# A change to a kernel

A Trainium2 kernel in raw Bass. Each change is traced through the code before it is run; then its result is given, and at the end why.

## The inputs

The reference program's inputs, by name, type and shape:

~~~text
L0_attn_x: float32 [2, 2048, 128]
L0_attn_Wq: float32 [128, 128]
L0_attn_Wk: float32 [128, 128]
L0_attn_Wv: float32 [128, 128]
L0_attn_Wo: float32 [128, 128]
L0_attn_Wf: float32 [16, 128]
L0_attn_delta: float32 [16]
L0_attn_norm_weight: float32 [128]
L0_ffn_Wr: float32 [8, 128]
L0_ffn_W1: float32 [8, 512, 128]
L0_ffn_W2: float32 [8, 128, 512]
L0_ffn_W3: float32 [8, 512, 128]
~~~

## The kernel

This version passes the check below. Parts that the changes do not touch are left out, as marked.

~~~python
from contextlib import ExitStack
import numpy as np
import concourse.bass as bass
from concourse import mybir
F32 = mybir.dt.float32
F16 = mybir.dt.float16
BF16 = mybir.dt.bfloat16
I32 = mybir.dt.int32
ALU = mybir.AluOpType
ACT = mybir.ActivationFunctionType
AX_X = mybir.AxisListType.X
P = 128
BATCH, SEQ, D = 2, 2048, 128
TOK = BATCH * SEQ
NCH = TOK // P
CPB = NCH // BATCH
H, HD = 16, 8
SUB = 64
NS = P // SUB
E, FF = 8, 512
FB = FF // P
R = E - 1
GRP = 4
NGRP = NCH // GRP
BW = 2 * P
BT = BW // P
N0 = TOK // BW
NBLK = N0 + R - 1
NTILE = NBLK * BT
ROW = D + 2
LN_EPS, RMS_EPS = 1e-5, 1e-6
WS = 64.0
HQ, QR = 4, P // 4
BIG = -1.0e30
DROWS = 3 * H + 3 * NS + SUB
NLB, NSEL = 3 * H, 3 * NS
CG = P // H
COLS = {}
# ... lines 39 to 44 left out
NCONST = _at
NKEPT = COLS["hsel"][1]
def head_of(row):
    return row // HD
# ... lines 49 to 53 left out
    def put(name, v):
        a, b = COLS[name]
        c[:, a:b] = v
# ... lines 57 to 83 left out
    def bits(a):
        return (np.ascontiguousarray(a).view(np.uint32) >> 16).astype(np.uint16)
    return bits(left), bits(right.reshape(DROWS, H * SUB))
def build(nc, x, wqkv, wo, wrf, delta, nw, w13, w2, const, dleft, dright, out,
          k_scr, lb_scr, elb_scr, xsort):
    dleft, dright = dleft.bitcast(BF16), dright.bitcast(BF16)
    with ExitStack() as ctx:
        def sb(name, shape, dt=F32):
            return ctx.enter_context(nc.sbuf_tensor(name, shape, dt))
        def sem(name):
            return ctx.enter_context(nc.semaphore(name))
        def wait(eng, s, value):
            if isinstance(value, int) and value <= 0:
                return
            eng.wait_ge(s, value)
        def at(eng, value):
            return value if isinstance(value, int) else eng.snap(value)
        def loop(eng, count, body, peel=1, start=0):
            for i in range(start, start + peel):
                body(i)
            if start + peel < count:
                with eng.Fori(start + peel, count) as i:
                    body(i)
        class Region:
            def __init__(self, name, kib):
                self.tensor, self.at, self.size = sb(name, [P, kib * 256]), 0, kib * 256
# ... lines 110 to 124 left out
            def again(self, at=0):
                self.at = at
        PS = ctx.enter_context(nc.psum_tensor("PS", [P, 8, 512], F32))
# ... lines 128 to 132 left out
        xh = sb("xh", [P, TOK], F16)
        xl = sb("xl", [P, TOK], F16)
        sdec = sb("sdec", [P, NCH, H])
        dec = sb("dec", [P, NCH * NS])
# ... lines 137 to 151 left out
        wqh = sb("wqh", [P, 3 * D], F16)
        wql = sb("wql", [P, 3 * D], F16)
        W = Region("W", 32)
# ... lines 155 to 173 left out
        F = Region("F", 16)
# ... lines 175 to 179 left out
        Z = Region("Z", 48)
        qT = Z.take([P, TOK])
        k2 = Z.take([P, NCH, D])
        v_sb = Z.take([P, NCH, D])
        Z.again()
        w2_sb = Z.take([P, E, FB, D])
        def cc(name):
            a, b = COLS[name]
            return kept_cst[:, a:b] if b <= NKEPT else early_cst[:, a - NKEPT:b - NKEPT]
        C = Region("C", 42)
# ... lines 190 to 205 left out
        lbT = C.take([P, NCH // CG * P])
# ... lines 207 to 217 left out
        state = C.take([P, 2, NS, D])
        um = C.take([P, 2, NS, D])
        def v_of(rows_, b):
            return vblk[rows_, b].rearrange("p q (h y) -> p q h y", y=QR + HD)[:, :, :, 0:HD]
# ... lines 222 to 224 left out
            def __missing__(self, name):
                self[name] = sem(name)
                return self[name]
        S = Sems()
        NCONSTDMA = 2
        NLBDMA = 3
        NPIECE = 4 * NGRP
        NHALF = 2 * E
        lg = PS[:, 2:4, :].rearrange("p b (c n) -> p (b c) n", n=2 * 512 // NCH)
        rank_ps = PS[:, 2, 0:NCH * R].rearrange("p (c e) -> p c e", e=R)
        ntok_ps = PS[:, 2, NCH * R:2 * NCH * R].rearrange("p (c e) -> p e c", e=R)
        def chunk(i, b, k=0):
            return ((b - k) % 2) * CPB + i + (b - k) // 2
        EARLY = 0
        def piece_bank(i):
            return 3 + (i + 1) % 5
        def piece_of(g, t):
            return NGRP + 3 * g + t
        def half_of(n, first):
            return n - first if 0 <= n - first < NHALF else None
        block = ctx.enter_context(nc.Block())
        @block.sync
        def _(sp):
            for g in range(NGRP):
# ... lines 249 to 254 left out
            def load_w(e):
                sp.dma_start(wstage[:, e % 4, :, :], w13[:, e:e + 1].rearrange("p o w f -> p (o w) f")
                             ).then_inc(S[f"stage_in{e % 4}"], 16)
            sp.wait_ge(S["xl_ready"], 4)
            for b in range(2):
                sp.dma_start(dR[0:NLB, b, :], dright[0:NLB, :]).then_inc(S["dstat_in"], 16)
# ... lines 261 to 266 left out
            def store_keys(g):
                v = g % 4
                sp.wait_ge(S["drained"], piece_of(g, 1) + 1)
                sp.dma_start(k_scr[g * GRP:(g + 1) * GRP].rearrange("c p i -> p c i"),
                             kT[:, v, :].rearrange("p (c i) -> p c i", i=P)).then_inc(S[f"k_out{v}"], 16)
            def load_keys(cs, b):
                sp.dma_start(k_now[:, b, :], k_scr[bass.ds(cs, 1)].rearrange("o p i -> p (o i)")
                             ).then_inc(S[f"k_in{b}"], 16)
            def load_exponents(cs, b):
                for s in range(NS):
                    sp.dma_start(dR[NLB + 3 * s:NLB + 3 * s + 3, b, :].rearrange("p (h i) -> p h i", i=SUB),
                                 lb_scr[:, bass.ds(cs, 1), :, s * SUB:(s + 1) * SUB].rearrange("p o h i -> p (o h) i")
                                 ).then_inc(S[f"dr_in{b}"], 16)
            def load_growth(cs, b):
                sp.dma_start(elb_now[:, b, :], elb_scr[cs].unsqueeze(1).broadcast_to([H, HD, P])
                             ).then_inc(S[f"elb_in{b}"], 16)
            def store_exponents(p):
                sp.wait_ge(S["lb_parts"], p + 1)
                sp.dma_start(lb_scr[p].rearrange("(g c) h t -> (c h) g t", c=CG),
                             lbS[:, p, :].rearrange("p (g t) -> p g t", t=P)).then_inc(S["lb_moved"], 16)
            def load_exponent_rows():
                sp.wait_ge(S["lb_moved"], 16 * NLBDMA)
                for p in range(3):
                    sp.dma_start(dL[p * H:(p + 1) * H], lb_scr[p].rearrange("c h t -> h c t")).then_inc(S["dl_in"], 16)
# ... lines 291 to 323 left out
            def load_rows(i):
                for u in range(2):
                    n = 2 * i + u
                    slots = bass.ds(at(sp, n * BW), BW)
                    wait(sp, S["xs_ps"], n - 1)
                    wait(sp, S["id_copied"], n - 1)
                    sp.dma_start(xrow[:, u], xsort[slots, :].rearrange("(t p) r -> p t r", p=P)
                                 ).then_inc(S[f"xrow_in{u}"], 16)
# ... lines 332 to 344 left out
        def _(pool):
# ... lines 346 to 352 left out
            def scatter(n):
                b, c = n % 2, chunk(n // 2, n % 2)
                wait(pool, S[f"scattered{b}"], 16 * (n // 2))
                pool.indirect_dma_start(xsort, bass.IndirectOffsetOnAxis(ap=slot_i[:, c:c + 1], axis=0),
                                        rows[:, c, :], None).then_inc(S[f"scattered{b}"], 16)
            def low(i):
                for u in range(2):
                    g = 2 * i + u
                    cols = bass.ds(g * GRP * P, GRP * P)
                    pool.wait_ge(S["xnT_sb"], g + 1)
                    pool.wait_ge(S["xh_ready"], g + 1)
                    pool.tensor_tensor(xl[:, cols], xnT[:, u, :], xh[:, cols], ALU.subtract).then_inc(S["xl_ready"], 1)
            low(0)
            pool.dma_start(xsort.rearrange("(p n) r -> p n r", n=NTILE), zero).then_inc(S["init_out"], 16)
            for i in range(1, NGRP // 2):
                low(i)
            pool.wait_ge(S["lbT_sb"], 1)
            rest = lbT
            for p in range(3):
                pool.tensor_copy(lbS[:, p, :], rest).then_inc(S["lb_parts"], 1)
                if p < 2:
                    pool.wait_ge(S["lb_parts"], p + 1)
                    pool.tensor_tensor(lb_sb, rest, lbS[:, p, :], ALU.subtract).then_inc(S["lb_rest"], 1)
                    pool.wait_ge(S["lb_rest"], p + 1)
                    rest = lb_sb
            pool.wait_ge(S["init_out"], 16)
            pool.memset(vblk, 0.0).then_inc(S["blocks_zero"], 1)
            pool.wait_ge(S["blocks_zero"], 1)
            pool.wait_ge(S["slots"], 1)
            for n in range(EARLY):
                scatter(n)
            pool.wait_ge(S["ident_in"], 16)
            pool.wait_ge(S["drained"], NPIECE)
            pool.wait_ge(S["sdec"], 1)
            def grown_queries(n):
                b, c = n % 2, chunk(n // 2, n % 2)
                wait(pool, S["pe_i"], n - 1)
                pool.wait_ge(S[f"elb_in{b}"], 16 * (n // 2) + 16)
                pool.tensor_tensor(q_dec[:, b, :], qT[:, c * P:(c + 1) * P], elb_now[:, b, :], ALU.mult
                                   ).then_inc(S["pool_qd"], 1)
            for n in range(NCH):
                b, c = n % 2, chunk(n // 2, n % 2)
                wait(pool, S["pe_a"], n - 1)
                pool.tensor_tensor(qblk[:, b], qT[:, c * P:(c + 1) * P].unsqueeze(1).broadcast_to([P, HQ, P]),
                                   cc("hsel").unsqueeze(2).broadcast_to([P, HQ, P]), ALU.mult).then_inc(S["pool_qb"], 1)
                wait(pool, S["pe_u"], n - 1)
                pool.tensor_tensor(kd[:, b, :].rearrange("p (h d) -> p h d", d=HD),
                                   k2[:, c, :].rearrange("p (h d) -> p h d", d=HD),
                                   sdec[:, c, :].unsqueeze(2).broadcast_to([P, H, HD]), ALU.mult
                                   ).then_inc(S["pool_kd"], 1)
                wait(pool, S["pe_av"], n - 1)
                pool.tensor_copy(v_of(slice(0, P), b), v_sb[:, c, :].rearrange("p (q h e) -> p q h e", q=HQ, h=HQ)
                                 ).then_inc(S["pool_v"], 1)
# ... lines 406 to 409 left out
            pool.wait_ge(S["act_attn"], NCH)
            pool.tensor_scalar(ssq, rows[:, :, D], 1.0 / D, RMS_EPS, ALU.mult, ALU.add).then_inc(S["ms"], 1)
            pool.wait_ge(S["ms"], 1)
            pool.tensor_tensor(rstd, ssq, minus_half.broadcast_to([P, NCH]), ALU.pow).then_inc(S["rms"], 1)
# ... lines 414 to 429 left out
        def _(act):
# ... lines 431 to 433 left out
            def deviation(g):
                gs = slice(g * GRP, (g + 1) * GRP)
                act.wait_ge(S["ln_aggr"], g + 1)
                act.activation(sdv[:, gs], mean_var[:, g % 2, :, 1], ACT.Sqrt, bias=eps_ln).then_inc(S["ln_sd"], 1)
            deviation(0)
            for g in range(NGRP):
# ... lines 440 to 447 left out
                if g == 4:
                    act.wait_ge(S["weights_in"], 16 * 3)
                    act.activation(wqh[:], wraw.rearrange("p w d -> p (w d)"), ACT.Copy, scale=WS).then_inc(S["wq_hi"], 1)
            act.activation(ssq[:, 0:1], one, ACT.Exp)
            def values(g):
                act.wait_ge(S["piece"], g + 1)
                act.activation(v_sb[:, g * GRP:(g + 1) * GRP, :].rearrange("p c d -> p (c d)"), PS[:, piece_bank(g), :],
                               ACT.Copy, scale=1.0 / WS).then_inc(S["drained"], 1)
            def queries_keys(g):
                v = g % 4
                for t, dst in enumerate((qT[:, g * GRP * P:(g + 1) * GRP * P], kT[:, v, :],
                                         k2[:, g * GRP:(g + 1) * GRP, :].rearrange("p c d -> p (c d)"))):
                    i = piece_of(g, t)
                    act.wait_ge(S["piece"], i + 1)
                    if t == 1:
                        wait(act, S[f"k_out{v}"], 16 * (g // 4))
                    act.activation(dst, PS[:, piece_bank(i), :], ACT.Silu, scale=1.0 / WS).then_inc(S["drained"], 1)
            for g in range(4):
                values(g)
            act.wait_ge(S["forget_abs"], 1)
            act.activation(ze, ze, ACT.Exp).then_inc(S["forget_exp"], 1)
            act.wait_ge(S["router_in"], 1)
            act.activation(rexp, rl, ACT.Exp).then_inc(S["router_exp"], 1)
            values(4)
            values(5)
            act.wait_ge(S["forget_exp"], 1)
            act.activation(ze, ze, ACT.Ln, bias=one).then_inc(S["forget_ln"], 1)
            values(6)
            values(7)
            act.wait_ge(S["cum_ps"], 1)
            act.activation(lb_sb, PS[:, 0, :], ACT.Copy).then_inc(S["lb_sb"], 1)
            act.wait_ge(S["xl_ready"], NGRP)
            act.wait_ge(S["init_out"], 16)
            queries_keys(0)
            act.wait_ge(S["lbT_ps"], 1)
            act.activation(lbT, PS[:, 0, :], ACT.Copy).then_inc(S["lbT_sb"], 1)
            for g in range(1, NGRP):
                queries_keys(g)
            act.wait_ge(S["tot_in"], 1)
            act.wait_ge(S["lb_rest"], 1)
            act.wait_ge(S["lbT_sb"], 1)
            act.activation(lbT, lbT, ACT.Exp).then_inc(S["elb_exp"], 1)
            act.wait_ge(S["suffix_ps"], 1)
            act.activation(sdec[:].rearrange("p c h -> p (c h)"), PS[:, 1, :], ACT.Exp).then_inc(S["sdec"], 1)
            act.wait_ge(S["tot_ps"], 1)
            act.activation(dec[:], PS[:, 0, 0:NCH * NS], ACT.Exp).then_inc(S["dec"], 1)
            def high_w(n):
                j = half_of(n, 2)
                if j is not None:
                    e, w = divmod(j, 2)
                    act.wait_ge(S[f"stage_in{e % 4}"], 16 * (e // 4) + 16)
                    act.activation(w13h[:, e, w, 0, :], wstage[:, e % 4, w, :], ACT.Copy, scale=WS).then_inc(S["w_hi"], 1)
            def attend(i):
                for b in range(2):
                    n = 2 * i + b
                    known = isinstance(n, int)
                    def has(k):
                        return not known or 0 <= n - k < NCH
                    def decays(half):
                        act.wait_ge(S["pe_d"], 2 * n + half + 1)
                        wait(act, S["dve_p"], 2 * n + half - 1)
                        act.activation(ebuf[:, half, :], PS[:, 0, :], ACT.Exp).then_inc(S["act_e"], 1)
                    if has(2):
                        act.wait_ge(S["pe_av"], n - 1)
                        wait(act, S["pe_w"], n - 3)
                        act.activation(oT[:, b, :].rearrange("p (s i) -> p s i", s=NS), PS[:, 5:7, 0:SUB], ACT.Copy
                                       ).then_inc(S["act_ot"], 1)
                    if has(0):
                        decays(0)
                    if has(2):
                        act.wait_ge(S["act_ot"], n - 1)
                        wait(act, S["pe_ss"], n - 3)
                        act.activation(squares[:, b, :], oT[:, b, :], ACT.Square).then_inc(S["act_sq"], 1)
                    if has(0):
                        decays(1)
                    if has(2):
                        act.wait_ge(S["pe_ss"], n - 1)
                        act.wait_ge(S[f"scattered{b}"], 16 * (i - 1) + 16)
                        act.activation(rows[:, bass.ds(chunk(i, b, 2), 1), 0:D + 1].rearrange("p o d -> p (o d)"),
                                       PS[:, 7, 0:D + 1], ACT.Copy).then_inc(S["act_attn"], 1)
                    high_w(n)
            act.wait_ge(S["lb_moved"], 16 * NLBDMA)
            for v in range(4):
                act.wait_ge(S[f"k_out{v}"], 16 * (NGRP // 4))
            act.wait_ge(S["slots"], 1)
            act.wait_ge(S["blocks_known"], 1)
            def sorted_hi(n, u):
                act.wait_ge(S["xs_ps"], n + 1)
                if not (isinstance(n, int) and n < 2):
                    act.wait_ge(S["f_b"], 2 * (N0 + n) - 2)
                wait(act, S["xs_lo"], n - 1)
                act.activation(xsh[:, u, :], PS[:, u, 0:BW], ACT.Copy).then_inc(S["xs_hi"], 1)
            for i in range(CPB + 1):
                attend(i)
            def silu_of(n):
                for half in range(2):
                    act.wait_ge(S["f_a"], 2 * n + half + 1)
                    wait(act, S["f_h"], 2 * n + half - 1)
                    act.activation(silu[:, half, :], PS[:, 2 + 4 * half, :], ACT.Silu, scale=1.0 / WS
                                   ).then_inc(S["f_silu"], 1)
            def y_copy(n, u, turn):
                act.wait_ge(S["f_y"], N0 + n + 1)
                wait(act, S[f"y_out{u}"], 16 * BT * turn)
                act.wait_ge(S["id_copied"], n + 1)
                for t in range(BT):
                    act.activation(ysb[:, u, t, :], PS[:, 4 + u, t * D:(t + 1) * D], ACT.Copy,
                                   scale=gate_sb[:, bass.ds(n * BT + t, 1)]).then_inc(S["y_sb"], 1)
            def first_expert(i):
                for v in range(2):
                    silu_of(2 * i + v)
            def routed(i):
                for v in range(2):
                    n, u = 2 * i + 1 + v, (1 + v) % 2
                    sorted_hi(n + 1, 1 - u)
                    silu_of(N0 + n)
                    y_copy(n - 1, 1 - u, i)
# ... lines 564 to 575 left out
        def _(dve):
            count = {}
            def link(ins, name):
                count[name] = count.get(name, 0) + 1
                ins.then_inc(S[name], 1)
                dve.wait_ge(S[name], count[name])
# ... lines 582 to 598 left out
            def low_w(n):
                j = half_of(n, 3)
                if j is not None:
                    e, w = divmod(j, 2)
                    dve.wait_ge(S["w_hi"], j + 1)
                    dve.scalar_tensor_tensor(w13h[:, e, w, 1, :], wstage[:, e % 4, w, :], WS, w13h[:, e, w, 0, :],
                                             ALU.mult, ALU.subtract).then_inc(S["w_lo"], 1)
            statistics(0)
            for g in range(NGRP):
# ... lines 608 to 619 left out
                if g == 5:
                    dve.wait_ge(S["wq_hi"], 1)
                    dve.wait_ge(S["weights_in"], 16 * 3)
                    dve.scalar_tensor_tensor(wql[:], wraw.rearrange("p w d -> p (w d)"), WS, wqh[:],
                                             ALU.mult, ALU.subtract).then_inc(S["wq_lo"], 1)
                    dve.tensor_scalar(wo_sb[:], wo_raw, nw_sb[:, 0:1], None, ALU.mult).then_inc(S["wo_ready"], 1)
            dve.wait_ge(S["logits_ready"], NGRP)
            dve.wait_ge(S["const_in"], 16 * NCONSTDMA)
            link(dve.tensor_tensor(zf, lg[:, :, E:E + H],
                                   delta_sb[:].unsqueeze(1).broadcast_to([P, NCH, H]), ALU.add), "forget")
            link(dve.tensor_scalar(zm, zf, 0.0, None, ALU.min), "forget")
            dve.scalar_tensor_tensor(ze, zm, 2.0, zf, ALU.mult, ALU.subtract).then_inc(S["forget_abs"], 1)
            link(dve.tensor_copy(rl, lg[:, :, 0:E]), "router")
            link(dve.tensor_reduce(rmax, rl, AX_X, ALU.max), "router")
# ... lines 634 to 643 left out
            link(dve.reciprocal(den, den2), "router")
            dve.scalar_tensor_tensor(g0, rexp[:, :, 0], 1.0 / WS, den, ALU.mult, ALU.mult).then_inc(S["gates"], 1)
            dve.scalar_tensor_tensor(rows[:, :, D + 1], ptop, 1.0 / WS, den, ALU.mult, ALU.mult).then_inc(S["gates"], 1)
            link(dve.tensor_tensor(eq, eq, cc("order").unsqueeze(1).broadcast_to([P, NCH, R]), ALU.mult), "router")
            link(dve.tensor_reduce(oscore, eq, AX_X, ALU.max), "router")
            dve.tensor_tensor(oh, eq, oscore.unsqueeze(2).broadcast_to([P, NCH, R]), ALU.is_equal).then_inc(S["onehot"], 1)
            dve.wait_ge(S["rank_ps"], 1)
            link(dve.tensor_copy(tt, ntok_ps), "router")
            link(dve.tensor_tensor_scan(incl.rearrange("p e c -> p (e c)"), cc("scan0"),
                                        tt.rearrange("p e c -> p (e c)"), 0.0, ALU.mult, ALU.add), "router")
            link(dve.tensor_tensor(off, incl[:, :, NCH - 1:NCH].broadcast_to([P, R, NCH]),
                                   cc("fill").unsqueeze(1).broadcast_to([P, R, NCH]), ALU.is_gt), "router")
            link(dve.tensor_reduce(nblk[:, 0, :], off, AX_X, ALU.add), "router")
# ... lines 657 to 667 left out
            link(dve.tensor_reduce(bsum, bcmp, AX_X, ALU.add), "router")
            dve.tensor_scalar(expert[:], bsum, 1.0, None, ALU.add).then_inc(S["blocks_known"], 1)
            dve.wait_ge(S["lbT_sb"], 1)
            dve.tensor_tensor(tot.rearrange("p (g c s) -> p g c s", c=CG, s=NS),
                              lbT.rearrange("p (g s i) -> p g s i", s=NS, i=SUB)[:, :, :, SUB - 1].unsqueeze(2)
                              .broadcast_to([P, NCH // CG, CG, NS]),
                              cc("cmask").unsqueeze(1).unsqueeze(3).broadcast_to([P, NCH // CG, CG, NS]),
                              ALU.mult).then_inc(S["tot_in"], 1)
            dve.wait_ge(S["gates"], 2)
            dve.wait_ge(S["ident_in"], 16)
            dve.wait_ge(S["init_out"], 16)
            link(dve.memset(state[:, :, 0, :], 0.0), "state_zero")
            dve.wait_ge(S["dec"], 1)
            for v in range(4):
                dve.wait_ge(S[f"k_out{v}"], 16 * (NGRP // 4))
            def attend(i):
                for b in range(2):
                    n, c = 2 * i + b, chunk(i, b)
                    known = isinstance(n, int)
                    def has(k):
                        return not known or 0 <= n - k < NCH
                    def scores(half):
                        dve.wait_ge(S["act_e"], 2 * n + half + 1)
                        dve.wait_ge(S["pe_a"], n + 1)
                        wait(dve, S["pe_av"], n - 1)
                        dve.tensor_tensor(pbuf[:, b, half * 512:(half + 1) * 512].rearrange("p (q x) -> p q x", q=2),
                                          ebuf[:, half, :].rearrange("p (q x) -> p q x", q=2),
                                          PS[:, 1 + 2 * half:3 + 2 * half, 0:HQ * SUB], ALU.mult
                                          ).then_inc(S["dve_p"], 1)
                    if has(0):
                        low_w(n)
                        dve.wait_ge(S["pe_u"], n + 1)
                        wait(dve, S["dve_s0"], n - 1)
                        dve.tensor_tensor(um[:, b].rearrange("p s (h e) -> p s h e", e=HD),
                                          PS[:, 5:7, P:2 * P].rearrange("p s (h e) -> p s h e", e=HD),
                                          cc("hmask").unsqueeze(1).unsqueeze(3).broadcast_to([P, NS, H, HD]),
                                          ALU.mult).then_inc(S["dve_um"], 1)
                        scores(0)
                        scores(1)
                        dve.wait_ge(S["dve_um"], n + 1)
                        wait(dve, S["pe_i"], n - 1)
                        dve.scalar_tensor_tensor(state[:, b, 1, :], state[:, b, 0, :], dec[:, bass.ds(c * NS, 1)],
                                                 um[:, b, 0, :], ALU.mult, ALU.add).then_inc(S["dve_s1"], 1)
                    if has(1):
                        u, cu = 1 - b, chunk(i, b, 1)
                        dve.wait_ge(S["pe_i"], n)
                        dve.wait_ge(S["dve_s1"], n)
                        dve.scalar_tensor_tensor(state[:, u, 0, :], state[:, u, 1, :], dec[:, bass.ds(cu * NS + 1, 1)],
                                                 um[:, u, 1, :], ALU.mult, ALU.add).then_inc(S["dve_s0"], 1)
            for i in range(CPB):
                attend(i)
            def sorted_lo(n, u, turn):
                dve.wait_ge(S[f"xrow_in{u}"], 16 * turn + 16)
                dve.tensor_copy(gate_sb[:, bass.ds(n * BT, BT)], xrow[:, u, :, D + 1])
                dve.tensor_copy(ids[:, bass.ds(n * BT, BT)], xrow[:, u, :, D].bitcast(I32)).then_inc(S["id_copied"], 1)
                dve.wait_ge(S["xs_hi"], n + 1)
                if not (isinstance(n, int) and n < 2):
                    dve.wait_ge(S["f_b"], 2 * (N0 + n) - 2)
                dve.tensor_tensor(xsl[:, u, :], PS[:, u, 0:BW], xsh[:, u, :], ALU.subtract).then_inc(S["xs_lo"], 1)
            def hidden(n, u):
                wait(dve, S["f_y"], n - 1)
                for half in range(2):
                    dve.wait_ge(S["f_silu"], 2 * n + half + 1)
                    dve.wait_ge(S["f_b"], 2 * n + half + 1)
                    dve.tensor_tensor(hid[:, u, 2 * half:2 * half + 2, :].rearrange("p f t -> p (f t)"),
                                      silu[:, half, :], PS[:, 3 + 4 * half, :], ALU.mult).then_inc(S["f_h"], 1)
            def add_first(n, u):
                dve.wait_ge(S["f_y"], n + 1)
                for t in range(BT):
                    cx = bass.ds(n * BT + t, 1)
                    dve.wait_ge(S["x_done"], n * BT + t + 1)
                    x_rows = x_sb[:, cx, :].rearrange("p o d -> p (o d)")
                    dve.scalar_tensor_tensor(x_rows, PS[:, 4 + u, t * D:(t + 1) * D], g0[:, cx], x_rows,
                                             ALU.mult, ALU.add).then_inc(S["dve_y"], 1)
            def first_expert(i):
                for v in range(2):
                    n, u = 2 * i + 1 + v, (1 + v) % 2
                    hidden(n, u)
                    add_first(n - 1, 1 - u)
            def routed(i):
                for v in range(2):
                    n, u = 2 * i + 1 + v, (1 + v) % 2
                    sorted_lo(n + 1, 1 - u, i + 1)
                    hidden(N0 + n, u)
# ... lines 752 to 763 left out
        def _(pe):
            def mm(out_, lhsT, rhs, start=True, stop=True):
                return pe.matmul(out_, lhsT, rhs, start=start, stop=stop)
            def split_product(out_, a_hi, a_lo, b_hi, b_lo):
                mm(out_, a_hi, b_hi, True, False)
                mm(out_, a_hi, b_lo, False, False)
                return mm(out_, a_lo, b_hi, False, True)
            pe.wait_ge(S["ident_in"], 16)
            for g in range(NGRP):
# ... lines 773 to 775 left out
                for j in range(GRP):
                    last = pe.transpose(PS[:, u, j * P:(j + 1) * P], rows[:, g * GRP + j, 0:D], cc("ident"))
                last.then_inc(S["xnT_ps"], 1)
                pe.wait_ge(S["xnT_sb"], g + 1)
                pe.wait_ge(S["wrf_in"], 16)
                for j in range(GRP):
                    last = mm(lg[:, g * GRP + j, 0:E + H], xnT[:, u, j * P:(j + 1) * P], wrf_sb[:])
                last.then_inc(S["logits_ready"], 1)
            def project(i):
                bank = piece_bank(i)
                if i == NGRP // 2:
                    pe.wait_ge(S["router_in"], 1)
                wait(pe, S["drained"], i - 4)
                g, t = (i, 2) if i < NGRP else divmod(i - NGRP, 3)
                if i < NGRP or t < 2:
                    pe.wait_ge(S["xl_ready"], g + 1)
                if i >= NGRP and t < 2:
                    w, cols = slice(t * D, (t + 1) * D), slice(g * GRP * P, (g + 1) * GRP * P)
                    last = split_product(PS[:, bank, :], wqh[:, w], wql[:, w], xh[:, cols], xl[:, cols])
                else:
                    w = slice(2 * D, 3 * D) if i < NGRP else slice(D, 2 * D)
                    for j in range(GRP):
                        tok = slice((g * GRP + j) * P, (g * GRP + j + 1) * P)
                        last = split_product(PS[:, bank, j * D:(j + 1) * D], xh[:, tok], xl[:, tok], wqh[:, w], wql[:, w])
                last.then_inc(S["piece"], 1)
            pe.wait_ge(S["wq_lo"], 1)
            pe.wait_ge(S["xh_ready"], NGRP)
            for i in range(10):
                project(i)
            pe.wait_ge(S["lf_ready"], 1)
            pe.wait_ge(S["const_in"], 16 * NCONSTDMA)
            mm(PS[:, 0, :], cc("cum"), lf).then_inc(S["cum_ps"], 1)
            mm(PS[:, 1, :], cc("suffix"), lf).then_inc(S["suffix_ps"], 1)
            project(10)
            pe.wait_ge(S["lb_sb"], 1)
            for g in range(NCH // CG):
                last = pe.transpose(PS[:, 0, g * P:(g + 1) * P], lb_sb[:, g * P:(g + 1) * P], cc("ident"))
            last.then_inc(S["lbT_ps"], 1)
            pe.wait_ge(S["onehot"], 1)
            flat = oh.rearrange("p c e -> p (c e)")
            mm(PS[:, 2, 0:NCH * R], cc("rank"), flat)
            mm(PS[:, 2, NCH * R:2 * NCH * R], cc("ones"), flat).then_inc(S["rank_ps"], 1)
            for i in range(11, 26):
                project(i)
            pe.wait_ge(S["tot_in"], 1)
            mm(PS[:, 0, 0:NCH * NS], cc("expand"), tot).then_inc(S["tot_ps"], 1)
            for i in range(26, NPIECE):
                project(i)
            def up(e, w, bank, hi, lo, blocks):
                for k, f in enumerate(blocks):
                    cols = slice(f * P, (f + 1) * P)
                    wt = [w13h[:, bass.ds(e, 1), w, part, cols].rearrange("p o f -> p (o f)") for part in range(2)]
                    last = split_product(PS[:, bank, k * BW:(k + 1) * BW], wt[0], wt[1], hi, lo)
                return last
            pe.wait_ge(S["drained"], NPIECE)
            pe.wait_ge(S["sdec"], 1)
            pe.wait_ge(S["dec"], 1)
            pe.wait_ge(S["slots"], 1)
            pe.wait_ge(S["dstat_in"], 16 * 5)
            pe.wait_ge(S["dl_in"], 16 * 3)
            pe.wait_ge(S["w2_first_in"], 16)
            pe.wait_ge(S["wo_ready"], 1)
            pe.wait_ge(S["state_zero"], 1)
            def step(i, b):
                n = 2 * i + b
                known = isinstance(n, int)
                def has(k):
                    return not known or 0 <= n - k < NCH
                u = 1 - b
                def exponents(half, ahead=0):
                    to, turn = (b + ahead) % 2, i + (b + ahead) // 2
                    pe.wait_ge(S[f"dr_in{to}"], 16 * NS * turn + 16 * NS)
                    wait(pe, S["act_e"], 2 * n + 2 * ahead + half)
                    mm(PS[:, 0, :], dL[:, bass.ds(chunk(i, b, -ahead), 1), :].rearrange("p o t -> p (o t)"),
                       dR[:, to, half * 512:(half + 1) * 512]).then_inc(S["pe_d"], 1)
                if known and n == 0:
                    exponents(0)
                if has(0):
                    pe.wait_ge(S["pool_qb"], n + 1)
                    pe.wait_ge(S[f"k_in{b}"], 16 * i + 16)
                    wait(pe, S["dve_p"], 2 * n)
                    for q in range(HQ):
                        rq = slice(q * QR, (q + 1) * QR)
                        for s in range(NS):
                            tok = slice(s * SUB, (s + 1) * SUB)
                            last = mm(PS[tok, 1 + q, 0:HQ * SUB].rearrange("p (h i) -> p h i", i=SUB),
                                      k_now[rq, b, tok], qblk[rq, b, :, tok])
                    last.then_inc(S["pe_a"], 1)
                    pe.wait_ge(S["pool_kd"], n + 1)
                    pe.wait_ge(S["pool_v"], n + 1)
                    wait(pe, S["act_ot"], n - 1)
                    for s in range(NS):
                        tok = slice(s * SUB, (s + 1) * SUB)
                        last = mm(PS[:, 5 + s, P:2 * P].rearrange("p (q h e) -> p q h e", q=HQ, h=HQ),
                                  kd[tok, b, :], v_of(tok, b))
                    last.then_inc(S["pe_u"], 1)
                    exponents(1)
                if has(2):
# ... lines 874 to 878 left out
                if has(1):
                    wait(pe, S["act_ot"], n - 1)
                    pe.wait_ge(S["dve_um"], min(n + 1, NCH) if known else n + 1)
                    pe.wait_ge(S["dve_s1"], n)
                    wait(pe, S["dve_s0"], n - 2)
                    pe.wait_ge(S["pool_qd"], n)
                    pe.wait_ge(S["dve_p"], 2 * n)
                    for s in range(NS):
                        tok = slice(s * SUB, (s + 1) * SUB)
                        last = mm(PS[:, 5 + s, 0:SUB], state[:, u, s, :], q_dec[:, u, tok], True, False)
                    last.then_inc(S["pe_i"], 1)
                    for k in range(HQ):
                        for q in range(HQ):
# ... lines 892 to 900 left out
            def attend(i):
                for b in range(2):
                    step(i, b)
            def turn_rows(n, u, turn):
                pe.wait_ge(S[f"xrow_in{u}"], 16 * turn + 16)
                wait(pe, S["xs_lo"], n - 1)
                for t in range(BT):
                    last = pe.transpose(PS[:, u, t * P:(t + 1) * P], xrow[:, u, t, 0:D], cc("ident"))
                last.then_inc(S["xs_ps"], 1)
            UNROLL = 10
            block_expert = [pe.alloc_register(f"block_expert{k}") for k in range(UNROLL + 1)]
            def experts_of(n, count):
                pe.load(block_expert[:count], expert[0:1, bass.ds(n, count)])
                return [pe.snap(reg, min_val=1, max_val=E - 1) for reg in block_expert[:count]]
            def up_half(n, e, half, hi, lo):
                wait(pe, S["f_silu"], 2 * n + half - 1)
                wait(pe, S["f_h"], 2 * n + half - 1)
                for w in range(2):
                    up(e, w, 2 + 4 * half + w, hi, lo, (2 * half, 2 * half + 1)).then_inc(S["f_" + "ab"[w]], 1)
            def up_first(n, half):
                tok = bass.ds(n * BW, BW)
                up_half(n, 0, half, xh[:, tok], xl[:, tok])
            def up_routed(n, u, e, half):
                pe.wait_ge(S["xs_hi"], n + 1)
                pe.wait_ge(S["xs_lo"], n + 1)
                up_half(N0 + n, e, half, xsh[:, u, :], xsl[:, u, :])
            def down(n, u, weights):
                pe.wait_ge(S["f_h"], 2 * n + 2)
                for t in range(BT):
                    for f in range(FB):
                        last = mm(PS[:, 4 + u, t * D:(t + 1) * D], hid[:, u, f, t * P:(t + 1) * P], weights[:, f, :],
                                  f == 0, f == FB - 1)
                last.then_inc(S["f_y"], 1)
            def down_first(n, u):
                wait(pe, S["dve_y"], BT * n - BT)
                down(n, u, w2_first[:])
            def down_routed(n, u, e):
                if isinstance(n, int) and n < 2:
                    pe.wait_ge(S["dve_y"], BT * (N0 + n) - BT)
                else:
                    pe.wait_ge(S["y_sb"], BT * n - BT)
                down(N0 + n, u, w2_sb[:, bass.ds(e, 1)].rearrange("p o f d -> p (o f) d"))
            def attend_four(j):
                for k in range(4):
                    attend(4 * j + k)
            loop(pe, CPB // 4 - 1, attend_four)
            attend_four(CPB // 4 - 1)
            pe.wait_ge(S["act_e"], 2 * NCH)
            pe.wait_ge(S["dve_p"], 2 * NCH)
            pe.wait_ge(S["w_lo"], NHALF)
            step(CPB, 0)
            up_first(0, 0)
            step(CPB, 1)
            pe.wait_ge(S["act_attn"], NCH)
            up_first(0, 1)
            def first_expert(i):
                for v in range(2):
                    n, u = 2 * i + 1 + v, (1 + v) % 2
                    up_first(n, 0)
                    up_first(n, 1)
                    down_first(n - 1, 1 - u)
# ... lines 962 to 972 left out
            def routed(i):
                for v in range(UNROLL):
                    n, u = UNROLL * i + 1 + v, (1 + v) % 2
                    turn_rows(n + 1, 1 - u, UNROLL // 2 * i + (v + 2) // 2)
                    if v == 0:
                        e = experts_of(UNROLL * i, UNROLL + 1)
                    up_routed(n, u, e[v + 1], 0)
                    up_routed(n, u, e[v + 1], 1)
                    down_routed(n - 1, 1 - u, e[v])
# ... lines 982 to 988 left out
def kernel(L0_attn_x, L0_attn_Wq, L0_attn_Wk, L0_attn_Wv, L0_attn_Wo, L0_attn_Wf, L0_attn_delta,
# ... lines 990 to 1008 left out
    args = [nc.dram_tensor(n, a.shape, mybir.dt.from_np(a.dtype), kind="ExternalInput").ap() for n, a in arrays.items()]
    args.append(nc.dram_tensor("out", (TOK + NBLK * BW, D), F32, kind="ExternalOutput").ap())
    for n, shape, dt in (("k_scr", (NCH, P, P), F32), ("lb_scr", (3, NCH, H, P), BF16),
                         ("elb_scr", (NCH, H, P), F32),
                         ("xsort", (NBLK * BW, ROW), F32)):
        args.append(nc.dram_tensor(n, shape, dt, kind="Internal").ap())
# ... lines 1015 to 1018 left out
~~~

## The check

Each version is built for the chip and then run in the instruction-level simulator with its race detector on. The run must end, and the outputs must be finite and agree with the reference within bounds. A version can fail by a data race, a semaphore race, a deadlock, NaN or inf, wrong values, a read of memory that it has not written, or a refusal by the build. The simulator fills memory that was never written with NaN and refuses most reads of bytes that still belong to an earlier tile. The race detector takes semaphore waits and drains, with what follows from them, as order. Queue order serves between TensorE's matmuls and transposes, except in the row-tile case below; on another engine it does not order a compute instruction's write after an earlier compute instruction's read, whatever the distance. It also counts as data races, when nothing orders them, two engines on one PSUM bank and 32-partition quadrant, reads included; two matmuls from different row tiles of one tiling mode into one bank and quadrant; and two Pool instructions in which different Q7 cores both read or both write the same 16 partitions, the cores being counted from each operand's start partition. A wait on an engine's compute instruction covers its earlier compute instructions. Most reads of SBUF or PSUM bytes last written under another tensor's name are refused, padding included.

## Change 1, to the kernel above

~~~diff
--- before.py
+++ after.py
@@ -228,7 +228,8 @@
         S = Sems()
         NCONSTDMA = 2
         NLBDMA = 3
-        NPIECE = 4 * NGRP
+        NEARLY = 6
+        NPIECE = NEARLY + 3 * NGRP
         NHALF = 2 * E
         lg = PS[:, 2:4, :].rearrange("p b (c n) -> p (b c) n", n=2 * 512 // NCH)
         rank_ps = PS[:, 2, 0:NCH * R].rearrange("p (c e) -> p c e", e=R)
@@ -239,7 +240,9 @@
         def piece_bank(i):
             return 3 + (i + 1) % 5
         def piece_of(g, t):
-            return NGRP + 3 * g + t
+            return NEARLY + 3 * g + t
+        def late_bank(g):
+            return (7, 5)[g - NEARLY]
         def half_of(n, first):
             return n - first if 0 <= n - first < NHALF else None
         block = ctx.enter_context(nc.Block())
@@ -382,8 +385,6 @@
             for n in range(EARLY):
                 scatter(n)
             pool.wait_ge(S["ident_in"], 16)
-            pool.wait_ge(S["drained"], NPIECE)
-            pool.wait_ge(S["sdec"], 1)
             def grown_queries(n):
                 b, c = n % 2, chunk(n // 2, n % 2)
                 wait(pool, S["pe_i"], n - 1)
@@ -392,10 +393,16 @@
                                    ).then_inc(S["pool_qd"], 1)
             for n in range(NCH):
                 b, c = n % 2, chunk(n // 2, n % 2)
+                if n < 3:
+                    pool.wait_ge(S["drained"], (piece_of(0, 2) + 1, piece_of(NGRP // 2, 2) + 1, NPIECE)[n])
+                if n == 3:
+                    pool.wait_ge(S["late_v"], NGRP - NEARLY)
                 wait(pool, S["pe_a"], n - 1)
                 pool.tensor_tensor(qblk[:, b], qT[:, c * P:(c + 1) * P].unsqueeze(1).broadcast_to([P, HQ, P]),
                                    cc("hsel").unsqueeze(2).broadcast_to([P, HQ, P]), ALU.mult).then_inc(S["pool_qb"], 1)
                 wait(pool, S["pe_u"], n - 1)
+                if n == 0:
+                    pool.wait_ge(S["sdec"], 1)
                 pool.tensor_tensor(kd[:, b, :].rearrange("p (h d) -> p h d", d=HD),
                                    k2[:, c, :].rearrange("p (h d) -> p h d", d=HD),
                                    sdec[:, c, :].unsqueeze(2).broadcast_to([P, H, HD]), ALU.mult
@@ -472,8 +479,6 @@
             values(5)
             act.wait_ge(S["forget_exp"], 1)
             act.activation(ze, ze, ACT.Ln, bias=one).then_inc(S["forget_ln"], 1)
-            values(6)
-            values(7)
             act.wait_ge(S["cum_ps"], 1)
             act.activation(lb_sb, PS[:, 0, :], ACT.Copy).then_inc(S["lb_sb"], 1)
             act.wait_ge(S["xl_ready"], NGRP)
@@ -483,14 +488,15 @@
             act.activation(lbT, PS[:, 0, :], ACT.Copy).then_inc(S["lbT_sb"], 1)
             for g in range(1, NGRP):
                 queries_keys(g)
-            act.wait_ge(S["tot_in"], 1)
-            act.wait_ge(S["lb_rest"], 1)
-            act.wait_ge(S["lbT_sb"], 1)
-            act.activation(lbT, lbT, ACT.Exp).then_inc(S["elb_exp"], 1)
-            act.wait_ge(S["suffix_ps"], 1)
-            act.activation(sdec[:].rearrange("p c h -> p (c h)"), PS[:, 1, :], ACT.Exp).then_inc(S["sdec"], 1)
-            act.wait_ge(S["tot_ps"], 1)
-            act.activation(dec[:], PS[:, 0, 0:NCH * NS], ACT.Exp).then_inc(S["dec"], 1)
+            act.wait_ge(S["suffix_sb"], 1)
+            act.activation(sdec[:], sdec[:], ACT.Exp).then_inc(S["sdec"], 1)
+            def growth():
+                act.wait_ge(S["tot_in"], 1)
+                act.wait_ge(S["lb_rest"], 1)
+                act.wait_ge(S["lbT_sb"], 1)
+                act.activation(lbT, lbT, ACT.Exp).then_inc(S["elb_exp"], 1)
+                act.wait_ge(S["tot_sb"], 1)
+                act.activation(dec[:], dec[:], ACT.Exp).then_inc(S["dec"], 1)
             def high_w(n):
                 j = half_of(n, 2)
                 if j is not None:
@@ -514,6 +520,8 @@
                                        ).then_inc(S["act_ot"], 1)
                     if has(0):
                         decays(0)
+                    if n == 0:
+                        growth()
                     if has(2):
                         act.wait_ge(S["act_ot"], n - 1)
                         wait(act, S["pe_ss"], n - 3)
@@ -647,6 +655,8 @@
             link(dve.tensor_tensor(eq, eq, cc("order").unsqueeze(1).broadcast_to([P, NCH, R]), ALU.mult), "router")
             link(dve.tensor_reduce(oscore, eq, AX_X, ALU.max), "router")
             dve.tensor_tensor(oh, eq, oscore.unsqueeze(2).broadcast_to([P, NCH, R]), ALU.is_equal).then_inc(S["onehot"], 1)
+            dve.wait_ge(S["suffix_ps"], 1)
+            dve.tensor_copy(sdec[:].rearrange("p c h -> p (c h)"), PS[:, 1, :]).then_inc(S["suffix_sb"], 1)
             dve.wait_ge(S["rank_ps"], 1)
             link(dve.tensor_copy(tt, ntok_ps), "router")
             link(dve.tensor_tensor_scan(incl.rearrange("p e c -> p (e c)"), cc("scan0"),
@@ -673,11 +683,16 @@
                               .broadcast_to([P, NCH // CG, CG, NS]),
                               cc("cmask").unsqueeze(1).unsqueeze(3).broadcast_to([P, NCH // CG, CG, NS]),
                               ALU.mult).then_inc(S["tot_in"], 1)
+            dve.wait_ge(S["tot_ps"], 1)
+            dve.tensor_copy(dec[:], PS[:, 0, 0:NCH * NS]).then_inc(S["tot_sb"], 1)
+            for g in range(NEARLY, NGRP):
+                dve.wait_ge(S["late_piece"], g - NEARLY + 1)
+                dve.tensor_scalar(v_sb[:, g * GRP:(g + 1) * GRP, :].rearrange("p c d -> p (c d)"),
+                                  PS[:, late_bank(g), :], 1.0 / WS, None, ALU.mult).then_inc(S["late_v"], 1)
             dve.wait_ge(S["gates"], 2)
             dve.wait_ge(S["ident_in"], 16)
             dve.wait_ge(S["init_out"], 16)
             link(dve.memset(state[:, :, 0, :], 0.0), "state_zero")
-            dve.wait_ge(S["dec"], 1)
             for v in range(4):
                 dve.wait_ge(S[f"k_out{v}"], 16 * (NGRP // 4))
             def attend(i):
@@ -704,6 +719,8 @@
                                           ALU.mult).then_inc(S["dve_um"], 1)
                         scores(0)
                         scores(1)
+                        if n == 0:
+                            dve.wait_ge(S["dec"], 1)
                         dve.wait_ge(S["dve_um"], n + 1)
                         wait(dve, S["pe_i"], n - 1)
                         dve.scalar_tensor_tensor(state[:, b, 1, :], state[:, b, 0, :], dec[:, bass.ds(c * NS, 1)],
@@ -781,32 +798,33 @@
                 for j in range(GRP):
                     last = mm(lg[:, g * GRP + j, 0:E + H], xnT[:, u, j * P:(j + 1) * P], wrf_sb[:])
                 last.then_inc(S["logits_ready"], 1)
+            def by_tokens(g, bank, t):
+                w = slice(t * D, (t + 1) * D)
+                for j in range(GRP):
+                    tok = slice((g * GRP + j) * P, (g * GRP + j + 1) * P)
+                    last = split_product(PS[:, bank, j * D:(j + 1) * D], xh[:, tok], xl[:, tok], wqh[:, w], wql[:, w])
+                return last
             def project(i):
                 bank = piece_bank(i)
-                if i == NGRP // 2:
+                if i == 4:
                     pe.wait_ge(S["router_in"], 1)
                 wait(pe, S["drained"], i - 4)
-                g, t = (i, 2) if i < NGRP else divmod(i - NGRP, 3)
-                if i < NGRP or t < 2:
-                    pe.wait_ge(S["xl_ready"], g + 1)
-                if i >= NGRP and t < 2:
+                g, t = (i, 2) if i < NEARLY else divmod(i - NEARLY, 3)
+                pe.wait_ge(S["xl_ready"], g + 1)
+                if i >= NEARLY and t < 2:
                     w, cols = slice(t * D, (t + 1) * D), slice(g * GRP * P, (g + 1) * GRP * P)
                     last = split_product(PS[:, bank, :], wqh[:, w], wql[:, w], xh[:, cols], xl[:, cols])
                 else:
-                    w = slice(2 * D, 3 * D) if i < NGRP else slice(D, 2 * D)
-                    for j in range(GRP):
-                        tok = slice((g * GRP + j) * P, (g * GRP + j + 1) * P)
-                        last = split_product(PS[:, bank, j * D:(j + 1) * D], xh[:, tok], xl[:, tok], wqh[:, w], wql[:, w])
+                    last = by_tokens(g, bank, 2 if i < NEARLY else 1)
                 last.then_inc(S["piece"], 1)
             pe.wait_ge(S["wq_lo"], 1)
             pe.wait_ge(S["xh_ready"], NGRP)
-            for i in range(10):
+            for i in range(11):
                 project(i)
             pe.wait_ge(S["lf_ready"], 1)
             pe.wait_ge(S["const_in"], 16 * NCONSTDMA)
             mm(PS[:, 0, :], cc("cum"), lf).then_inc(S["cum_ps"], 1)
             mm(PS[:, 1, :], cc("suffix"), lf).then_inc(S["suffix_ps"], 1)
-            project(10)
             pe.wait_ge(S["lb_sb"], 1)
             for g in range(NCH // CG):
                 last = pe.transpose(PS[:, 0, g * P:(g + 1) * P], lb_sb[:, g * P:(g + 1) * P], cc("ident"))
@@ -815,11 +833,11 @@
             flat = oh.rearrange("p c e -> p (c e)")
             mm(PS[:, 2, 0:NCH * R], cc("rank"), flat)
             mm(PS[:, 2, NCH * R:2 * NCH * R], cc("ones"), flat).then_inc(S["rank_ps"], 1)
-            for i in range(11, 26):
+            for i in range(11, 24):
                 project(i)
             pe.wait_ge(S["tot_in"], 1)
             mm(PS[:, 0, 0:NCH * NS], cc("expand"), tot).then_inc(S["tot_ps"], 1)
-            for i in range(26, NPIECE):
+            for i in range(24, NPIECE):
                 project(i)
             def up(e, w, bank, hi, lo, blocks):
                 for k, f in enumerate(blocks):
@@ -827,9 +845,8 @@
                     wt = [w13h[:, bass.ds(e, 1), w, part, cols].rearrange("p o f -> p (o f)") for part in range(2)]
                     last = split_product(PS[:, bank, k * BW:(k + 1) * BW], wt[0], wt[1], hi, lo)
                 return last
-            pe.wait_ge(S["drained"], NPIECE)
-            pe.wait_ge(S["sdec"], 1)
-            pe.wait_ge(S["dec"], 1)
+            pe.wait_ge(S["suffix_sb"], 1)
+            pe.wait_ge(S["tot_sb"], 1)
             pe.wait_ge(S["slots"], 1)
             pe.wait_ge(S["dstat_in"], 16 * 5)
             pe.wait_ge(S["dl_in"], 16 * 3)
@@ -850,6 +867,7 @@
                        dR[:, to, half * 512:(half + 1) * 512]).then_inc(S["pe_d"], 1)
                 if known and n == 0:
                     exponents(0)
+                    pe.wait_ge(S["drained"], NPIECE)
                 if has(0):
                     pe.wait_ge(S["pool_qb"], n + 1)
                     pe.wait_ge(S[f"k_in{b}"], 16 * i + 16)
@@ -861,6 +879,10 @@
                             last = mm(PS[tok, 1 + q, 0:HQ * SUB].rearrange("p (h i) -> p h i", i=SUB),
                                       k_now[rq, b, tok], qblk[rq, b, :, tok])
                     last.then_inc(S["pe_a"], 1)
+                    if known and n == 0:
+                        for g in range(NEARLY, NGRP):
+                            by_tokens(g, late_bank(g), 2).then_inc(S["late_piece"], 1)
+                        pe.wait_ge(S["late_v"], NGRP - NEARLY)
                     pe.wait_ge(S["pool_kd"], n + 1)
                     pe.wait_ge(S["pool_v"], n + 1)
                     wait(pe, S["act_ot"], n - 1)
@@ -940,11 +962,8 @@
                 else:
                     pe.wait_ge(S["y_sb"], BT * n - BT)
                 down(N0 + n, u, w2_sb[:, bass.ds(e, 1)].rearrange("p o f d -> p (o f) d"))
-            def attend_four(j):
-                for k in range(4):
-                    attend(4 * j + k)
-            loop(pe, CPB // 4 - 1, attend_four)
-            attend_four(CPB // 4 - 1)
+            for i in range(CPB):
+                attend(i)
             pe.wait_ge(S["act_e"], 2 * NCH)
             pe.wait_ge(S["dve_p"], 2 * NCH)
             pe.wait_ge(S["w_lo"], NHALF)
~~~

### Trace

**Step 1. The hunks, in order.**
- Constants: `NEARLY = 6`, `NPIECE = NEARLY + 3 * NGRP`. TOK = 4096, NCH = 32, NGRP = 8, so NPIECE falls from 32 to 30. `piece_of(g, t)` becomes 6 + 3g + t, and `late_bank` gives banks 7 and 5 for g = 6 and 7.
- Pool: the waits on `drained` ≥ NPIECE and `sdec` leave the preamble and become per-n waits at n = 0, 1, 2, plus `late_v` at n = 3 and `sdec` before `kd`.
- ACT: `values(6)` and `values(7)` go. `sdec` and `dec` exponentials now run in place in SBUF, gated by `suffix_sb` and `tot_sb`. `growth()` moves into `attend` at n = 0.
- DVE: a copy of bank 1 into `sdec`, a copy of bank 0 into `dec`, two `tensor_scalar` reads of banks 7 and 5 into `v_sb`. The `dec` wait moves into `attend`.
- PE: `by_tokens` is factored out, project ranges become 0–10, 11–23, 24–29. Waits on `drained`, `sdec`, `dec` before `step` become `suffix_sb` and `tot_sb`. Step n = 0 gains `drained`, the late pieces and a `late_v` wait. The attention loop is unrolled.

**Step 2. Do pieces 0–10 get their banks and drains?** `piece_bank(i)` is 3 + (i+1)%5: pieces 0–4 use 4, 5, 6, 7, 3, and piece 5 uses 4 again. Bank 3 holds part of `lg`, whose first user is piece 4, and `if i == 4: pe.wait_ge(S["router_in"], 1)` precedes it. Piece 10 uses bank 4 and waits `drained` ≥ 6. ACT has drained values 0–5 by then without needing `cum_ps`: `values(5)` stands ahead of `act.wait_ge(S["cum_ps"], 1)`. Piece 10 reuses the bank of piece 5, which the sixth drain covers. This closes on `wait(pe, S["drained"], i - 4)`.

**Step 3. Does the middle of the projection advance?** After piece 10, PE issues the cum and suffix products into banks 0 and 1. ACT copies bank 0 to `lb_sb`, PE transposes, ACT drains group 0 (`drained` = 9) and writes `lbT`. Piece 11 needs 7, piece 23 needs 19. DVE issues `onehot`, then `dve.wait_ge(S["suffix_ps"], 1)`. PE increments `suffix_ps` before it waits on `onehot`, so no cycle arises. Then `rank_ps` arrives and the router goes on.

The new DVE copy reads fp32 from PSUM and writes SBUF, which the engine may do. ACT exponentiates `sdec` only after `suffix_sb`, and `sdec` was written by that copy under the same name.

**Step 4. `tot`.** DVE writes `tot` after `lbT_sb`; PE waits `tot_in`, then writes bank 0 with `tot_ps`. DVE waits `tot_ps`, copies `dec`, and increments `tot_sb`. PE carries on with pieces 24–29, of which the last needs `drained` ≥ 25; ACT drains them in `queries_keys` with no wait on DVE beyond finished counts. All 30 drains complete. ACT then does `sdec` and enters `attend(0)`, where `decays(0)` waits `pe_d` ≥ 1.

**Step 5. Pool counts.** n = 0 uses chunk 0, group 0: `piece_of(0, 2) + 1` = 9, which covers pieces 6, 7, 8. n = 1 uses chunk 16, group 4: piece 20, count 21. n = 2 takes all 30. Group 6 values (chunks 24–27) are first needed at n = 17, behind `late_v` at n = 3. Values of group 4 were drained early. The counts agree. Where `qblk` and `kd` lie relative to older scratch is left out, so the earlier start of Pool cannot be judged there; `pool.wait_ge(S["slots"], 1)` still precedes it.

**Step 6. Who lets the late pieces run?** DVE, after `tot_sb`, enters
`for g in range(NEARLY, NGRP): dve.wait_ge(S["late_piece"], g - NEARLY + 1)`.
The first trip waits `late_piece` ≥ 1. The only printed increment is on PE, in step n = 0:
`by_tokens(g, late_bank(g), 2).then_inc(S["late_piece"], 1)`, after the score matmuls.

What must PE pass before step n = 0? The hunk drops `drained`, `sdec` and `dec`, and keeps `slots`, `dstat_in`, `dl_in`. The lines following that hunk are unchanged:
`pe.wait_ge(S["w2_first_in"], 16)`, `pe.wait_ge(S["wo_ready"], 1)`, `pe.wait_ge(S["state_zero"], 1)`.
The hunk's nine old lines end at `dl_in`, and the next hunk begins inside `exponents`, so the `state_zero` wait survives between them.

Who increments `state_zero`? DVE, through `link(dve.memset(state[:, :, 0, :], 0.0), "state_zero")`. In the changed file that line stands after the late loop, behind the waits on `gates`, `ident_in` and `init_out`.

So DVE waits `late_piece` ≥ 1 before it can reach the memset, and PE waits `state_zero` ≥ 1 before it can issue the first late piece. Each engine's own stream is in order, and a wait holds everything behind it. Neither count can move: `late_piece` stays 0, `state_zero` stays 0.

**Step 7. Could anything else open the cycle?** `state_zero` is named in the printed code only at the memset and at the PE wait. `link` increments once per call and then waits for its own count, so an extra earlier call would have had to be a second zeroing of the state, which nothing printed shows. The late pieces are issued only under `known and n == 0` within `step`, and no call to `step` precedes the wait. In the version before the change, the memset had no dependency on step 0, so the same wait was met. The suspicion is therefore followed to a stop on every schedule.

**Step 8. What the other engines do.** ACT stands in `decays(0)` on `pe_d` ≥ 1, which PE never raises since `exponents(0)` is also past the `state_zero` wait. Pool may do n = 0, then n = 1 and onward until it stops, at n = 2 on `pe_a` ≥ 1 at the latest. Nobody frees PE or DVE.

**Step 9. The remaining places, briefly.** Banks 7 and 5 at the late pieces: PE has waited `drained` ≥ 30, so ACT's reads of those banks are over, and the `late_v` wait precedes the `pe_u` matmuls into bank 5. The Trainium skill's PSUM page counts two engines on one bank and quadrant as a collision; here semaphores would separate them. `growth()` at n = 0 follows `decays(0)`, and `dec` is awaited by DVE before its first use. None of this would be reached past the stop.

**Step 10. Weighing.** The cycle between DVE's `late_piece` wait and PE's `state_zero` wait is certain on every schedule. A race from Pool's earlier start is only possible and rests on lines left out. The forecast is that the run stalls before the first attention step, with PE and DVE each waiting for the other.

Verdict before the run: it deadlocks (chance of passing: 3 in 100).

### Result

The version deadlocked.

~~~text
DeadlockException: Deadlock detected!
simulate(): machine quiescent with 9 timeline(s) still parked — deadlock:
  Core 0: DVE waits for PE, PE waits for DVE.
  The program has branches, so an instruction said to be still to come may never run.
  Core 0: DVE is stuck at I-2282 (TensorScalarPtr, kernel.py:690): late_piece (Sem219) is 0 and must be >= 1. PE I-3558 (Matmult, kernel.py:783) would add 1, but comes 22 instructions after I-3534, where PE is stuck; 1 more instruction would add to it.
  Core 0: PE is stuck at I-3534 (EventSemaphore, just before kernel.py:783): state_zero (Sem220) is 0 and must be >= 1. DVE I-2288 (Memset, kernel.py:695) would add 1, but comes 3 instructions after I-2282, where DVE is stuck.
  Core 0: SP is stuck at I-112 (DMACopy, kernel.py:307): elb_exp (Sem130) is 0 and must be >= 1. ACT I-1297 (Activation, kernel.py:497) would add 1, but comes 2 instructions after I-1293, where ACT is stuck.
  Core 0: PL is stuck at I-471 (TensorTensor, kernel.py:392): elb_in0 (Sem132) is 0 and must be >= 16. SP I-114 (DMACopy, kernel.py:284) would add 16, but comes 1 instruction after I-112, where SP is stuck; 15 more instructions would add to it.
  Core 0: ACT is stuck at I-1293 (Activation, kernel.py:515): pe_d (Sem135) is 0 and must be >= 1. PE I-3535 (Matmult, kernel.py:783) would add 1, but comes 1 instruction after I-3534, wher
~~~

## Trying a fix

Step 6 found this fault: DVE is stuck at I-2282 on `late_piece` ≥ 1, PE at I-3534 on `state_zero` ≥ 1, and the memset I-2288 stands behind the late loop. The repair tried here zeroes the state before DVE waits for late pieces.

~~~diff
--- before.py
+++ after.py
@@ -686,12 +686,12 @@
             dve.wait_ge(S["tot_ps"], 1)
             dve.tensor_copy(dec[:], PS[:, 0, 0:NCH * NS]).then_inc(S["tot_sb"], 1)
+            dve.wait_ge(S["gates"], 2)
+            dve.wait_ge(S["ident_in"], 16)
+            dve.wait_ge(S["init_out"], 16)
+            link(dve.memset(state[:, :, 0, :], 0.0), "state_zero")
             for g in range(NEARLY, NGRP):
                 dve.wait_ge(S["late_piece"], g - NEARLY + 1)
                 dve.tensor_scalar(v_sb[:, g * GRP:(g + 1) * GRP, :].rearrange("p c d -> p (c d)"),
                                   PS[:, late_bank(g), :], 1.0 / WS, None, ALU.mult).then_inc(S["late_v"], 1)
-            dve.wait_ge(S["gates"], 2)
-            dve.wait_ge(S["ident_in"], 16)
-            dve.wait_ge(S["init_out"], 16)
-            link(dve.memset(state[:, :, 0, :], 0.0), "state_zero")
             for v in range(4):
                 dve.wait_ge(S[f"k_out{v}"], 16 * (NGRP // 4))
~~~

The memset now waits only for `gates`, `ident_in`, `init_out` and earlier DVE work, none of which needs step 0. PE can then pass `state_zero`, issue the scores and both late pieces, and let DVE raise `late_v` to 2. No count changes. The remaining risk is a fault the stall hid: Pool's first `qblk` write, now earlier, may share bytes with scratch such as `tot`, and SP's load order is left out. Passing is the likelier outcome. Chance of passing: 80 in 100.

The patched version passed the check.

The run confirms that the cycle is gone and that no second fault shows in the simulator; the patched version was not run on a chip. The patch cures the fault and gives up nothing of the change: `late_piece` needed `state_zero` anyway, so the loop gains no order. PE's `state_zero` wait could instead move below the late pieces, ahead of `state`'s first use in `step`; that variant was not run. The forecast's overlap of `qblk` and `tot` was a guess at left-out lines.

## Why change 1 failed

An engine's stream is in order, so a wait holds every later increment of that engine; two engines that each wait for an increment behind the other's wait both stop. The rule comes from the code's waits and the message. Before the change, no DVE wait ahead of the memset needed `step`. The Trainium skill's page on debugging hangs names unsatisfiable semaphore waits as a usual cause of a hang.

The trace in hindsight. The forecast before the first run was right. Step 6 decided it, by pairing the `late_piece` wait with the memset behind it and the surviving `state_zero` wait in front of `step`; step 7 holds too. Step 8 had ACT stopped on `pe_d`, as reported, and bounded Pool's stop at n = 2; Pool in fact stopped on `elb_in0`, in `grown_queries`, whose call is in left-out lines. Step 5 left Pool's earlier start open because buffer placement is left out; the patched version keeps that start and passed, so the simulator finds no fault there, which settles nothing about the chip.

To carry over. When a change makes one engine wait for work that another engine issues later, list every wait in front of that work and check that none needs, directly or through another engine, an increment the first engine issues behind its own new wait.
